# A change to a kernel

A Trainium2 kernel in raw Bass. Each change is traced through the code before it is run; then its result is given, and at the end why.

## The inputs

From the reference program:

~~~python
kernel_name = 'mk_conv_seq_d4_conv_nchw64_r4_9de1a8'
~~~

The reference program's inputs, by name, type and shape:

~~~text
x: float32 [8, 16, 64, 64]
L0_conv_ln_w: float32 [16]
L0_conv_ln_b: float32 [16]
L0_conv_w01: float32 [16, 1, 1, 7]
L0_conv_b01: float32 [16]
L0_conv_w11: float32 [16, 1, 1, 11]
L0_conv_b11: float32 [16]
L0_conv_w21: float32 [16, 1, 1, 21]
L0_conv_b21: float32 [16]
L0_conv_w02: float32 [16, 1, 7, 1]
L0_conv_b02: float32 [16]
L0_conv_w12: float32 [16, 1, 11, 1]
L0_conv_b12: float32 [16]
L0_conv_w22: float32 [16, 1, 21, 1]
L0_conv_b22: float32 [16]
L0_conv_proj_w: float32 [16, 16]
L0_conv_proj_b: float32 [16]
L1_conv_gauss_kernel: float32 [9, 9]
L1_conv_w1: float32 [16, 32]
L1_conv_b1: float32 [32]
L1_conv_w2: float32 [32, 1]
L1_conv_b2: float32 [1]
L2_conv_shift1: float32 [1, 16, 1, 1]
L2_conv_shift2: float32 [1, 16, 1, 1]
L2_conv_weight: float32 [16, 16, 3, 3]
L2_conv_w1: float32 [1, 16, 1, 1]
L2_conv_gamma: float32 [16]
L2_conv_beta: float32 [16]
L2_conv_running_mean: float32 [16]
L2_conv_running_var: float32 [16]
L3_conv_gauss_kernel: float32 [9, 9]
L3_conv_w1: float32 [16, 32]
L3_conv_b1: float32 [32]
L3_conv_w2: float32 [32, 1]
L3_conv_b2: float32 [1]
~~~

## The kernel

This version passes the check below. Parts that the changes do not touch are left out, as marked.

~~~python
from contextlib import ExitStack
import numpy as np
import concourse.bass as bass
from concourse import mybir
F32 = mybir.dt.float32
F32R = mybir.dt.float32r
ALU = mybir.AluOpType
ACT = mybir.ActivationFunctionType
P = 128
B, C, H, W = 8, 16, 64, 64
HEADS = 8
CP = C // HEADS
PIX = H * W
BANK = 512
ROWS = BANK // W
CHUNKS = PIX // BANK
PXT = PIX // P
KW = (21, 11, 7)
CENTRE = KW[0] // 2
BAND = H + W - 1
KG = 9
R = KG // 2
BLK = 8
PADDED = H + 2 * R
CB = W // BLK
RB = H // BLK
QC = 2 * BLK
HIDDEN = 32
HALF = B // 2
OFF_BAND = -1e34
TAPS = 9
LN_EPS = 1e-5
L2_EPS_SQ = 1e-24
NORM_EPS = 1e-5
VECS = ["ln_w", "ln_b", "proj_b", "shift1", "shift2", "gamma", "beta", "mean", "var", "w1",
        "g1_b1", "g1_b2", "g3_b1", "g3_b2"]
VEC = {name: i for i, name in enumerate(VECS)}
def spread(ap, shape):
    return ap.broadcast_to(list(shape))
def build(nc, d, band, out):
    keep = ExitStack()
    with keep:
        def sb(stack, name, shape):
            return stack.enter_context(nc.sbuf_tensor(name, shape, F32))
        def sem(name):
            return keep.enter_context(nc.semaphore(name))
        ident = sb(keep, "ident", [P, P])
        vec = sb(keep, "vec", [P, len(VECS)])
        pad_a = sb(keep, "pad_a", [P, PADDED, PADDED])
        ps = keep.enter_context(nc.psum_tensor("ps", [P, 8, BANK], F32))
        later = {}
        for name, shape in (("gmask", [P, 2, P]), ("outblk", [P, 2, 64]), ("hot", [P, 32]),
                            ("g1_gband", [P, 2, P]), ("g1_w1", [P, 2, P]), ("g1_w2", [P, 2, 32]),
                            ("g3_gband", [P, 2, P]), ("g3_w1", [P, 2, P]), ("g3_w2", [P, 2, 32]),
                            ("c_weight", [P, TAPS * P])):
            later[name] = (sb(keep, name, shape), sem(name + "_in"))
        with ExitStack() as l0:
            x0 = sb(l0, "x0", [P, PIX])
            xrow = sb(l0, "xrow", [P, HEADS, B, H])
            xcol = sb(l0, "xcol", [P, HEADS, B, W])
            toep = sb(l0, "toep", [P, 2, C, P])
            onehot = sb(l0, "onehot", [P, 8, 32])
            rn = sb(l0, "rn", [P, HEADS * 16])
            beta = sb(l0, "beta_o", [P, 2])
            projblk = sb(l0, "projblk", [P, P])
            const_in = sem("const_in")
            x_again = sem("x_again")
            with ExitStack() as ln:
                l0_norm(nc, sem, lambda n, s: sb(ln, n, s), d, ident, vec, pad_a, ps, x0,
                        xrow, xcol, toep, onehot, beta, projblk, const_in, later, band, x_again)
            o1c = sb(l0, "o1c", [P, HEADS, B, W])
            o2r = sb(l0, "o2r", [P, HEADS, B, H])
            with ExitStack() as cv:
                l0_conv(nc, sem, lambda n, s: sb(cv, n, s), ident, onehot, ps, xrow, xcol, toep, projblk,
                        beta, o1c, o2r, rn)
# ... lines 76 to 82 stand in the diff
                l0_attention(nc, sem, lambda n, s: sb(hd, n, s), ident, ps,
                             xrow, o1c, xcol, o2r, rn, attn_c, attn_r, after)
        pad_b = sb(keep, "pad_b", [P, PADDED, PADDED])
        norm = sb(keep, "norm", [P, 2])
        wb = keep.enter_context(nc.sbuf_tensor("wb", [P, TAPS, P], F32R))
        with ExitStack() as g:
            negative = sb(g, "negative", [P, TAPS * P])
            raw, raw_in = later["c_weight"]
            wb_ready = sem("wb_ready")
            blur(nc, sem, lambda n, s: sb(g, "g1_" + n, s), "g1", later, ident, vec, ps, pad_a, norm, pad_b, None, None,
                 beside=lambda dve: binary_weights(dve, raw, negative, wb, raw_in, wb_ready))
        with ExitStack() as c:
            binconv(nc, sem, lambda n, s: sb(c, n, s),
                    lambda n, s: c.enter_context(nc.sbuf_tensor(n, s, F32R)), vec, ps, wb, norm, pad_a, pad_b)
        with ExitStack() as g:
            blur(nc, sem, lambda n, s: sb(g, "g3_" + n, s), "g3", later, ident, vec, ps, pad_b, norm, None,
                 pad_a[:].rearrange("p h w -> p (h w)"), out)
def turned_view(lay):
    return lay[:].rearrange("p n b h -> p (n b h)").rearrange("p (m i) -> p m i", i=32)
def l0_norm(nc, sem, sb, d, ident, vec, pad_a, ps, x0, xrow, xcol, toep, onehot, beta,
            projblk, const_in, later, band, x_again):
    centre = sb("centre", [P, P])
    meansel = sb("meansel", [P, 32])
    var_row = sb("var_row", [P, 2 * BANK])
    taps = sb("taps", [2 * C, len(KW), BAND])
    windows = sb("windows", [P, 2, C, W])
    mask = sb("mask", [P, 2, 2])
    nb = len(KW) * C + 1
    bias_lhs = sb("bias_lhs", [nb, 2])
    bias_rhs = sb("bias_rhs", [nb, P])
    xc = sb("xc", [P, PIX])
    sq = sb("sq", [P, PIX])
    var = sb("var", [P, PXT * B])
    std = sb("std", [P, PXT * B])
    rstd = sb("rstd", [P, PXT, B])
    wide = sb("wide", [P, PXT, CP, B, HEADS])
    x_in = [sem(f"x_in{j}") for j in range(4)]
    centre_in = sem("centre_in")
    centred = sem("centred")
    xc_copied = sem("xc_copied")
    squared = sem("squared")
    bias_mm = sem("bias_mm")
    bias_read = sem("bias_read")
    zeroed = sem("zeroed")
    taps_in = sem("taps_in")
    taps_summed = sem("taps_summed")
    band_out = sem("band_out")
    windows_in = sem("windows_in")
    toep_ready = sem("toep_ready")
    var_mm = sem("var_mm")
    var_out = [sem(f"var_out{a}") for a in range(2)]
    var_turned = sem("var_turned")
    eps_added = sem("eps_added")
    rooted = sem("rooted")
    rstd_ready = sem("rstd_ready")
    rstd_wide = [sem(f"rstd_wide{cp}") for cp in range(CP)]
    rstd_spread = sem("rstd_spread")
    scaled = sem("scaled")
    normed = sem("normed")
    turned = sem("turned")
    evac_v = sem("evac_v")
    evac_s = sem("evac_s")
    CONSTS = 8
    with nc.Block() as block:
        @block.sync
        def _(sp):
            xv = d["x"].rearrange("b (n cp) h w -> cp b n (h w)", cp=CP)
            sp.dma_start(centre[:], d["centre"]).then_inc(centre_in, 16)
            for j in range(4):
                cols = slice(j * PIX // 4, (j + 1) * PIX // 4)
                for cp in range(CP):
                    sp.dma_start(x0[64 * cp:64 * cp + 64, cols],
                                 xv[cp].rearrange("b n f -> (b n) f")[:, cols]).then_inc(x_in[j], 16)
            sp.wait_ge(taps_summed, 2)
            sp.dma_start(band, taps[:, 0, :]).then_inc(band_out, 16)
            sp.wait_ge(band_out, 16)
            for t in range(2):
                for k in range(2):
                    src = bass.AP(tensor=band.tensor, offset=t * C * BAND, ap=[[1, W], [BAND, C], [1, W]])
                    part = slice(64 * k, 64 * k + 64) if t == 0 else slice(k, P, 2)
                    sp.dma_start(windows[part, t], src).then_inc(windows_in, 16)
            for name, (t, arrived) in later.items():
                sp.dma_start(t[:], d[name]).then_inc(arrived, 16)
            sp.wait_ge(centred, CHUNKS)
            sp.dma_start(x0[:], d["x"].rearrange("b c h w -> (b c) (h w)")).then_inc(x_again, 16)
        @block.gpsimd
        def _(pool):
# ... lines 170 to 172 left out
            pool.tensor_tensor(toep[:, 0].rearrange("p c (k w) -> p c k w", k=2),
                               spread(windows[:, 0, :, ::-1].unsqueeze(2), [P, C, 2, W]),
                               spread(mask[:, 0].unsqueeze(1).unsqueeze(3), [P, C, 2, W]), ALU.mult)\
# ... lines 176 to 181 left out
        def _(pe):
            pe.wait_ge(centre_in, 16)
            for j in range(CHUNKS):
                if j % 2 == 0:
                    pe.wait_ge(x_in[j // 2], 32)
                pe.matmul(ps[:, j, :], centre[:], x0[:, j * BANK:(j + 1) * BANK],
# ... lines 188 to 191 left out
            for a in range(2):
                pe.wait_ge(xc_copied, 6 + a)
                for q in range(4):
                    pe.wait_ge(squared, 4 * a + q + 1)
                    mm = pe.matmul(ps[32 * q:32 * q + 32, 5 + a, :], meansel[:],
                                   sq[:, BANK * (4 * a + q):BANK * (4 * a + q + 1)], start=True, stop=True)
                mm.then_inc(var_mm, 1)
            for a in range(2):
                pe.wait_ge(xc_copied, 1 + a)
                pe.wait_ge(var_out[a], 1)
                for c in range(4):
                    tr = pe.transpose(ps[:, a, P * c:P * c + P], var_row[:, BANK * a + P * c:BANK * a + P * c + P],
                                      ident[:])
                tr.then_inc(var_turned, 1)
            pe.wait_ge(bias_read, 1)
            for t in range(PXT):
                if t % 4 == 0:
                    for cp in range(CP):
                        pe.wait_ge(rstd_wide[cp], t // 4 + 1)
                tr = pe.transpose(ps[:, t // 4, P * (t % 4):P * (t % 4) + P],
                                  wide[:, t].rearrange("p c b n -> p (c b n)"), ident[:])
                if t % 4 == 3:
                    tr.then_inc(rstd_spread, 1)
            for base, lines in ((0, sq[:].rearrange("p (i m) -> p i m", m=P)),
                                (CHUNKS, sq[:].rearrange("p (m i) -> p i m", m=P))):
                for g in range(CHUNKS):
# ... lines 218 to 221 left out
                    for i in range(4):
                        tr = pe.transpose(ps[:, g, P * i:P * i + P], lines[:, 4 * g + i], ident[:])
                    tr.then_inc(turned, 1)
# ... lines 225 to 228 left out
        def widen(copy, j, cp):
            tiles = slice(4 * j, 4 * j + 4)
            copy(wide[:, tiles, cp], spread(rstd[:, tiles, :].unsqueeze(3), [P, 4, B, HEADS]))\
                .then_inc(rstd_wide[cp], 1)
        @block.scalar
        def _(act):
            act.dma_start(taps[:], d["taps"]).then_inc(taps_in, 16)
            for t, name in ((meansel, "meansel"), (ident, "ident"), (vec, "vec"), (bias_lhs, "bias_lhs"),
# ... lines 237 to 239 left out
            for j in range(CHUNKS):
# ... lines 241 to 248 left out
            for j in range(CHUNKS):
                widen(act.copy, j, 1)
            for j in range(CHUNKS):
                act.wait_ge(scaled, j + 1)
                act.activation(sq[:, j * BANK:(j + 1) * BANK], xc[:, j * BANK:(j + 1) * BANK],
                               ACT.Identity, bias=vec[:, VEC["ln_b"]:VEC["ln_b"] + 1],
                               scale=vec[:, VEC["ln_w"]:VEC["ln_w"] + 1]).then_inc(normed, 1)
            for lay, base in ((xrow, 0), (xcol, CHUNKS)):
                for g in range(1, CHUNKS, 2):
                    act.wait_ge(turned, base + g + 1)
                    act.copy(turned_out(lay, g), turned_in(g)).then_inc(evac_s, 1)
        @block.vector
        def _(dve):
            dve.wait_ge(taps_in, 16)
            for k in (1, 2):
                if k == 2:
                    dve.wait_ge(taps_summed, 1)
                dve.tensor_tensor(taps[:, 0], taps[:, 0], taps[:, k], ALU.add).then_inc(taps_summed, 1)
            for j in range(CHUNKS):
# ... lines 268 to 273 left out
            for a in range(2):
                dve.wait_ge(var_turned, a + 1)
                tiles = ps[:, a, :].rearrange("p (c q m) -> p q c m", c=4, q=4)[:, :, :, 0:B]
                dve.tensor_scalar(var[:].rearrange("p (a q c b) -> p a q c b", a=2, q=4, c=4)[:, a], tiles,
                                  LN_EPS, None, ALU.add).then_inc(eps_added, 1)
# ... lines 279 to 281 left out
            for j in range(CHUNKS):
                widen(dve.tensor_copy, j, 0)
            for j in range(CHUNKS):
# ... lines 285 to 287 left out
            for lay, base in ((xrow, 0), (xcol, CHUNKS)):
                for g in range(0, CHUNKS, 2):
                    dve.wait_ge(turned, base + g + 1)
                    dve.tensor_copy(turned_out(lay, g), turned_in(g)).then_inc(evac_v, 1)
def l0_conv(nc, sem, sb, ident, onehot, ps, xrow, xcol, toep, projblk, beta, o1c, o2r, rn):
    img = [sb(f"conv_img{t}", [P, H, W]) for t in range(2)]
    biased = sb("biased", [P, 4, BANK])
    sqs = sb("sqs", [P, HEADS, BANK])
    sums = sb("norm_sums", [P, BANK])
    nsq = sb("nsq", [P, HEADS, 4, HALF])
    root = sb("root", [P, HEADS * 16])
# ... lines 299 to 318 left out
    JOBS = 2 * CHUNKS
    TENSORS = ((xrow, 1, 0, 0), (o1c, 2, 0, 1), (xcol, 3, 1, 0), (o2r, 0, 1, 1))
    SUM_BANK, NORM_BANK = 6, 7
    STRIP = 16
    ON_POOL = (2, 5, 7)
    def lines(t, inner, strip, side):
        across, along = slice(STRIP * strip, STRIP * strip + STRIP), slice(32 * side, 32 * side + 32)
# ... lines 326 to 328 left out
    def wait_evacuated(eng, j, on_v, on_s):
        eng.wait_ge(on_v, j // 2 + 1)
        if j > 0:
            eng.wait_ge(on_s, (j + 1) // 2)
    with nc.Block() as block:
        @block.tensor
        def _(pe):
            for j in range(JOBS):
                t, n = divmod(j, HEADS)
                if j >= 4:
                    wait_evacuated(pe, j - 4, conv_v, conv_s)
                for cp in range(CP):
                    mm = pe.matmul(ps[:, j % 4, 256 * cp:256 * cp + 256], toep[:, t, CP * n + cp, :],
                                   channels(t, n)[:, cp], start=True, stop=True)
                mm.then_inc(conv_mm, 1)
            for j in range(JOBS):
                t, g = divmod(j, CHUNKS)
                if g == 0:
                    wait_evacuated(pe, (t + 1) * HEADS - 1, conv_v, conv_s)
# ... lines 348 to 351 left out
                for i in range(4):
                    mm = pe.transpose(ps[:, j % 4, P * i:P * i + P], turned_view(lay[t])[:, :, 4 * g + i], ident[:])
                mm.then_inc(turn_mm, 1)
            def norm_sums(i, half):
                heads = range(4 * half, 4 * half + 4)
                pe.wait_ge(squared_p, len(ON_POOL) * i + sum(m <= heads[-1] for m in ON_POOL))
                pe.wait_ge(squared_s, (HEADS - len(ON_POOL)) * i + sum(m not in ON_POOL for m in range(heads[-1] + 1)))
                for m in heads:
                    q = 32 * (m % 4)
                    mm = pe.matmul(ps[q:q + 32, SUM_BANK, :], onehot[:, 2 * TENSORS[i][1] + half, :], sqs[:, m, :],
                                   start=(i == 0 and half == 0), stop=(i == 3 and half == 1))
                mm.then_inc(summed, 1)
            for i, (_, _, t, inner) in enumerate(TENSORS):
                for g in range(CHUNKS):
                    j = CHUNKS * i + g
# ... lines 367 to 372 left out
                    strip, late = divmod(g, 2)
                    for cp in range(CP):
                        for side in range(2):
                            q = 64 * cp + 32 * side
                            mm = pe.matmul(ps[q:q + 32, j % 4, :],
                                           projblk[:, 64 * cp + 32 * late:64 * cp + 32 * late + 32],
                                           lines(t, inner, strip, side),
                                           start=True, stop=True)
                    mm.then_inc(proj_mm, 1)
# ... lines 382 to 386 left out
            for k in range(4):
                tr = pe.transpose(ps[:, NORM_BANK, P * k:P * k + P], sums[:, P * k:P * k + P], ident[:])
            tr.then_inc(nsq_mm, 1)
        @block.gpsimd
        def _(pool):
            for i in range(len(TENSORS)):
                pool.wait_ge(proj_out, CHUNKS * (i + 1))
# ... lines 394 to 398 left out
        def evacuate(eng, copy, odd, on_conv, on_turn):
            for j in range(odd, JOBS, 2):
                t, n = divmod(j, HEADS)
                eng.wait_ge(conv_mm, j + 1)
                copy(channels(t, n), ps[:, j % 4, :].rearrange("p (c b i) -> p c b i", c=CP, b=B))\
                    .then_inc(on_conv, 1)
            for j in range(odd, JOBS, 2):
                t, g = divmod(j, CHUNKS)
                eng.wait_ge(turn_mm, j + 1)
# ... lines 408 to 414 left out
        def _(act):
            def act_square(i, m):
                act.wait_ge(proj_out, CHUNKS * (i + 1))
# ... lines 418 to 422 left out
            for i, (_, _, t, _) in enumerate(TENSORS):
                for g in range(CHUNKS):
                    j = CHUNKS * i + g
# ... lines 426 to 428 left out
                    act.activation(biased[:, j % 4, :], ps[:, j % 4, :], ACT.Identity, bias=beta[:, t:t + 1],
                                   scale=1.0).then_inc(proj_biased, 1)
                    if i > 0 and g not in ON_POOL:
                        act_square(i - 1, g)
            for m in range(HEADS):
# ... lines 434 to 438 left out
        def _(dve):
            evacuate(dve, dve.tensor_copy, 0, conv_v, turn_v)
            for i, (dst, _, _, inner) in enumerate(TENSORS):
                for g in range(CHUNKS):
                    j = CHUNKS * i + g
                    strip, late = divmod(g, 2)
                    block = biased[:, j % 4, :].rearrange("p (a h q) -> p a h q", a=STRIP // 2, h=2) if inner == 0 else \
                        biased[:, j % 4, :].rearrange("p (a q h) -> p a h q", a=STRIP // 2, h=2)
                    dve.wait_ge(proj_biased, j + 1)
                    dve.transpose(dst[:, :, HALF * late:HALF * late + HALF, STRIP * strip:STRIP * strip + STRIP]
# ... lines 449 to 458 left out
def l0_attention(nc, sem, sb, ident, ps, o1r, o1c, o2c, o2r, rn, attn_c, attn_r, after):
    q1 = [sb(f"q1{s}", [P, B, H]) for s in range(2)]
    q2 = [sb(f"q2{s}", [P, B, W]) for s in range(2)]
    k1 = sb("k1", [P, B, H])
    k2 = sb("k2", [P, B, W])
# ... lines 464 to 466 left out
    V = H + 1
# ... lines 468 to 478 left out
    averaged = sem("averaged")
    attn_out = sem("attn_out")
    QUAD = [(64 * cp, 64 * cp + 64) for cp in range(CP)]
    NORM, SCORE, OUT = (0, 1), (2, 3), ((4, 5), (6, 7))
    def wait_apart(eng, semaphore, value):
        eng.wait_ge(semaphore, value)
        eng.nop(nofuse=True)
# ... lines 486 to 491 left out
    def spread_norms(pe, m, s, pair):
        if pair == 0:
            pe.wait_ge(rn_head, m + 1)
        for t in (2 * pair, 2 * pair + 1):
            if not (is0(m) and pair == 0):
                pe.wait_ge(unit, 4 * m + t - 1)
            for k in range(4):
                tr = pe.transpose(ps[:, NORM[t % 2], P * k:P * k + P],
                                  spread(rnh[s][:, 4 * t + k:4 * t + k + 1], [P, P]), ident[:])
            tr.then_inc(rn_spread, 1)
    def scores(pe, m, s):
        for t, (q, k) in enumerate(((q1[s], k1), (q2[s], k2))):
            pe.wait_ge(unit, 4 * m + 2 * t + 2)
            for b in range(B):
                for lo, hi in QUAD:
                    mm = pe.matmul(ps[lo:hi, SCORE[t], 64 * b:64 * b + 64], k[:, b, :], q[:, b, :],
                                   start=True, stop=True)
            mm.then_inc(score_mm, 1)
    def outputs(pe, m, s, t):
        wait_apart(pe, exped, 2 * m + t + 1)
        wait_apart(pe, v_head, 2 * m + t + 1)
        if not is0(m):
            wait_apart(pe, attn_out, 2 * m + t - 1)
        for first in range(2):
            for b0 in range(B // 2):
                for i, (b, bank) in enumerate(((b0, OUT[t][0]), (b0 + 4, OUT[t][1]))):
                    lo, hi = QUAD[first ^ i]
                    mm = pe.matmul(ps[lo:hi, bank, V * b0:V * b0 + V], e[t][lo:hi, b, :],
                                   v[s][t][lo:hi, b, :], start=True, stop=True)
        mm.then_inc(av_mm, 1)
    def pe_head(pe, m, s, more):
        scores(pe, m, s)
        for t in range(2):
            if more:
                spread_norms(pe, m + 1, 1 - s, t)
            outputs(pe, m, s, t)
    def values(act, m, s):
        for t, src in enumerate((o1c, o2r)):
            if not (isinstance(m, int) and m < 2):
                act.wait_ge(av_mm, 2 * (m - 2) + t + 1)
            act.copy(v[s][t][:, :, 0:H], head(src, m).rearrange("p (b h) -> p b h", b=B)).then_inc(v_head, 1)
    def act_head(act, m, s, more):
        for t in range(2):
            act.wait_ge(score_mm, 2 * m + t + 1)
            act.activation(flat(e[t]), ps[:, SCORE[t], :], ACT.Exp).then_inc(exped, 1)
        if more:
            values(act, m + 1, 1 - s)
    def normalise(dve, m, s, pair):
        dst = ((q1[s], k1), (q2[s], k2))[pair]
        src = ((o2r, o1r), (o1c, o2c))[pair]
        if not (isinstance(m, int) and m < 2):
            dve.wait_ge(attn_out, 2 * (m - 2) + 2)
        for i in range(2):
            t = 2 * pair + i
            dve.wait_ge(rn_spread, 4 * m + t + 1)
            dve.tensor_tensor(flat(dst[i]), head(src[i], m), ps[:, NORM[i], :], ALU.mult).then_inc(unit, 1)
    def finish(dve, m, s, t):
        sums = ps[:, OUT[t][0]:OUT[t][1] + 1, 0:HALF * V].rearrange("p k (b c) -> p k b c", c=V)
        dve.wait_ge(av_mm, 2 * m + t + 1)
        if not is0(m):
            dve.wait_ge(averaged, 2 * m + t - 1)
        dve.reciprocal(rz[t][:].rearrange("p (k b) -> p k b", k=2), sums[:, :, :, H]).then_inc(rz_ready, 1)
        dve.wait_ge(rz_ready, 2 * m + t + 1)
        if not is0(m):
            dve.wait_ge(attn_out, 2 * m + t - 1)
        dve.tensor_tensor(mean[t][:].rearrange("p (k b) h -> p k b h", k=2), sums[:, :, :, 0:H],
                          spread(rz[t][:].rearrange("p (k b) -> p k b", k=2).unsqueeze(3), [P, 2, HALF, H]),
                          ALU.mult).then_inc(averaged, 1)
        dve.wait_ge(averaged, 2 * m + t + 1)
        dst = (attn_c, attn_r)[t][:, :, bass.ds(m, 1), :].rearrange("p b o h -> p b (o h)")
        dve.tensor_tensor(dst, mean[t][:], (q2, q1)[t][s][:], ALU.add).then_inc(attn_out, 1)
    def dve_head(dve, m, s, more):
        for t in range(2):
            if more:
                normalise(dve, m + 1, 1 - s, t)
            finish(dve, m, s, t)
    def norms(pool, m, s):
        if not (isinstance(m, int) and m < 2):
            pool.wait_ge(rn_spread, 4 * (m - 1))
        pool.tensor_copy(rnh[s][:], rn[:, bass.ds(16 * m, 16)]).then_inc(rn_head, 1)
    def pool_head(pool, m, s, more):
        if more:
            norms(pool, m + 1, 1 - s)
    def heads_of(eng, head_steps):
        for m in range(2):
            head_steps(eng, m, m, True)
        with eng.Fori(0, 2) as i:
            for p in range(2):
                head_steps(eng, 2 * i + 2 + p, p, True)
        for m in range(HEADS - 2, HEADS):
            head_steps(eng, m, m % 2, m + 1 < HEADS)
# ... lines 583 to 588 stand in the diff
        def _(pe):
            for pair in range(2):
# ... lines 591 to 608 stand in the diff
            for s in range(2):
# ... lines 610 to 621 stand in the diff
    columns = attn_c[:].rearrange("p (q b) n w -> p q w (b n)", q=2)
    rows = attn_r[:].rearrange("p (q b) n h -> p q h (b n)", q=2)
    HALF_H, HALF_W, STRIP = H // 2, W // 2, 16
# ... lines 625 to 677 stand in the diff
        return sem_(f"{tag}_{name}")
    names = (tag + "_w1", tag + "_w2", tag + "_gband", "gmask", "hot")
    w1, w2, gband_in, gmask, hot = (later[name][0] for name in names)
    arrived = [later[name][1] for name in names]
    gband = sb("exponents", [P, 2, P])
    hid = [[sb(f"hid{s}{i}", [P, CB, BLK, BLK]) for i in range(2)] for s in range(2)]
    relu = sb("relu", [P, BANK])
    sm = [sb(f"sm{i}", [P, 4 * 4 * B]) for i in range(2)]
    scl = [sb(f"scl{i}", [P, 4, 4 * B]) for i in range(2)]
    diag = [[sb(f"diag{s}{h}", [P, 16, 32]) for h in range(2)] for s in range(2)]
    MX = C + 1
    xt = [sb(f"xt{g}", [P, CB, B, MX]) for g in range(RB + 1)]
    wgt = [[sb(f"wgt{s}{h}", [P, 2, 2, 2, 16, 32]) for h in range(2)] for s in range(2)]
    swung = [sb(f"swung{h}", [P, 16, 32]) for h in range(2)]
    rz = [sb(f"rzb{h}", [P, 16]) for h in range(2)]
    mix = sb("mix", [P, 16, 32])
    low = [sb(f"low{s}", [P, BANK]) for s in range(2)]
    stats = sb("stats", [P, RB, 6])
    mv = sb("mv", [P, 2])
    std = sb("stdb", [P, 2])
    shift = sb("shift", [P, 1])
    band_ready = sem("band_ready")
    ones_set = sem("ones_set")
    hid_mm = sem("hid_mm")
    hid_out = [sem(f"hid_out{i}") for i in range(2)]
    ks_mm = sem("ks_mm")
    relu_out = sem("relu_out")
    ks_turned = sem("ks_turned")
    small = sem("small")
    diag_ready = sem("diag_ready")
    staged = sem("staged")
    xt_mm = sem("xt_mm")
    xt_out_s = sem("xt_out_s")
    xt_out_v = sem("xt_out_v")
    logit = sem("logit")
    weight = sem("weight")
    blurred = sem("blurred")
    swung_out = sem("swung_out")
    rz_ready = sem("rz_ready")
    mixed = sem("mixed")
    low_ready = sem("low_ready")
    enhanced = sem("enhanced")
    stat = sem("stat")
    tail = sem("tail")
    rooted = sem("rooted")
    finished = [sem(f"finished{k}") for k in range(2)]
    stored = sem("stored")
    KS_BANK, XT_BANK, O_BANK = (4, 5), (6, 7), (6, 7)
    BATCH = 4
    XT_ON_ACT = 3
    def pixel_rows(r):
        return pad[:, BLK * r + R:BLK * r + R + BLK, R:R + W]
    def pair(n):
        return 2 * (n % 3)
    def pe_hidden(pe, r):
        if r >= 2:
            for i in range(2):
                pe.wait_ge(hid_out[i], r - 1)
        for i in range(2):
            part = slice(64 * i, 64 * i + 64)
            pe.matmul(ps[:, 2 * (r % 2) + i, :], w1[part, i, :],
                      pad[part, BLK * r + R:BLK * r + R + BLK, R:R + W], start=True, stop=True).then_inc(hid_mm, 1)
    def hid_in(r, i):
        return ps[:, 2 * (r % 2) + i, :].rearrange("p (r k c) -> p r k c", r=BLK, k=CB)
    def hid_to(r, i):
        return hid[r % 2][i][:].rearrange("p k r c -> p r k c")
    def act_hidden(act, r):
        act.wait_ge(hid_mm, 2 * r + 1)
        if r >= 2:
            act.wait_ge(ks_mm, r - 1)
        act.activation(hid_to(r, 0), hid_in(r, 0), ACT.Relu, bias=vec[:, VEC[tag + "_b1"]:VEC[tag + "_b1"] + 1],
                       scale=1.0).then_inc(hid_out[0], 1)
    def dve_hidden(dve, r):
        dve.wait_ge(hid_mm, 2 * r + 2)
        if r >= 2:
            dve.wait_ge(ks_mm, r - 1)
        dve.tensor_scalar(hid_to(r, 1), hid_in(r, 1), vec[:, VEC[tag + "_b1"]:VEC[tag + "_b1"] + 1], 0.0,
                          ALU.add, ALU.max).then_inc(hid_out[1], 1)
    def pe_ks(pe, r):
        for i in range(2):
            pe.wait_ge(hid_out[i], r + 1)
        for i in range(2):
            for k in range(4):
                px = hid[r % 2][i][:, 2 * k:2 * k + 2].rearrange("p t r c -> p (t r c)")
                mm = pe.matmul(ps[32 * k:32 * k + 32, KS_BANK[r // BATCH], P * (r % BATCH):P * (r % BATCH) + P],
                               w2[:, i, :], px, start=(i == 0), stop=(i == 1))
        mm.then_inc(ks_mm, 1)
    def dve_relu(dve, part):
        dve.wait_ge(ks_mm, BATCH * (part + 1))
        if part:
            dve.wait_ge(ks_turned, part)
        dve.tensor_scalar(relu[:], ps[:, KS_BANK[part], :], vec[:, VEC[tag + "_b2"]:VEC[tag + "_b2"] + 1],
                          0.0, ALU.add, ALU.max).then_inc(relu_out, 1)
    def pe_ks_turn(pe, part):
        pe.wait_ge(relu_out, part + 1)
        for k in range(BATCH):
            tr = pe.transpose(ps[:, KS_BANK[part], P * k:P * k + P], relu[:, P * k:P * k + P], ident[:])
        tr.then_inc(ks_turned, 1)
    def dve_small(dve, part):
        dve.wait_ge(ks_turned, part + 1)
        ks = ps[:, KS_BANK[part], :].rearrange("p (q m) -> p q m", m=32)[:, :, 0:B]
        dve.tensor_scalar(sm[0][:].rearrange("p (q b) -> p q b", b=B), ks, 20.0, 1.0, ALU.mult, ALU.add)\
            .then_inc(small, 1)
        dve.wait_ge(small, 3 * part + 1)
        dve.tensor_tensor(sm[1][:], sm[0][:], sm[0][:], ALU.mult).then_inc(small, 1)
        dve.wait_ge(small, 3 * part + 2)
        dve.reciprocal(scl[part][:].rearrange("p r q -> p (r q)"), sm[1][:]).then_inc(small, 1)
    def tile(g):
        spare = wgt[1][g // 4 % 2][:].rearrange("p t v u a n -> p (t v u a n)")
        return spare[:, 1024 * (g % 4):1024 * (g % 4) + 1024].rearrange("p (k r c) -> p k r c", k=CB, r=BLK)
    def pool_stage(pool, g):
        if g == 8:
            pool.wait_ge(xt_mm, 2)
        for odd in range(2):
            cols = pad[:, BLK * g:BLK * g + BLK, BLK * odd:BLK * odd + W]
            pool.tensor_copy(tile(g).rearrange("p (k o) r c -> p o k r c", o=2)[:, odd],
                             cols.rearrange("p r (k c) -> p k r c", c=QC)).then_inc(staged, 1)
    def xt_evacuated(eng, g, k):
        if k == 0 and g < XT_ON_ACT:
            eng.wait_ge(xt_out_s, g + 1)
        else:
            eng.wait_ge(xt_out_v, g + 1 if g < XT_ON_ACT else XT_ON_ACT + 2 * (g - XT_ON_ACT) + k + 1)
    def pe_xt(pe, g):
        pe.wait_ge(staged, 2 * g + 2)
        for k in range(2):
            if g > 0:
                xt_evacuated(pe, g - 1, k)
            for j in range(4):
                cb = 4 * k + j
                tr = pe.transpose(ps[:, XT_BANK[k], P * j:P * j + P],
                                  tile(g)[:, cb].rearrange("p r c -> p (r c)"), ident[:])
            tr.then_inc(xt_mm, 1)
    def xt_copy(eng, copy, g, k, done):
        eng.wait_ge(xt_mm, 2 * g + k + 1)
        copy(xt[g][:, 4 * k:4 * k + 4, :, 0:C],
             ps[:, XT_BANK[k], :].rearrange("p (k b m) -> p k b m", k=4, b=B)).then_inc(done, 1)
    def pe_fill(pe, f):
# ... lines 815 to 819 left out
        for g in range(4):
            part = slice(32 * g, 32 * g + 32)
            mm = pe.matmul(ps[:, pair(2 * f + g // 2) + g % 2, :], gband[part, t, :],
                           diag[r % 2][h][part].rearrange("p a n -> p (a n)"), start=True, stop=True)
        mm.then_inc(logit, 1)
    def act_weight(act, n):
# ... lines 826 to 829 left out
        act.activation(wgt[r % 2][h][:, t, parity].rearrange("p u a n -> p (u a n)"),
                       ps[:, pair(n):pair(n) + 2, :].rearrange("p u n -> p (u n)"), ACT.Exp).then_inc(weight, 1)
    def pe_blur(pe, r, h, parity):
# ... lines 833 to 838 left out
        for k in range(4):
            cb = 2 * k + parity
            for t in range(2):
                for j in range(4):
                    mm = pe.matmul(ps[32 * j:32 * j + MX, O_BANK[h], 64 * cb:64 * cb + 64],
                                   xt[r + t][:, cb, 2 * j + h, :], wgt[r % 2][h][:, t, parity, :, 4 * k + j, :],
                                   start=(t == 0), stop=(t == 1))
        if parity == 1:
            mm.then_inc(blurred, 1)
# ... lines 848 to 858 left out
    def dve_low(dve, r):
# ... lines 860 to 862 left out
        dve.transpose(low[r % 2][:], mix[:].rearrange("p a n -> p (a n)")).then_inc(low_ready, 1)
    def pool_enhance(pool, r):
        pool.wait_ge(low_ready, r + 1)
        rows = pixel_rows(r).rearrange("p r (k c) -> p r k c", c=BLK)
        pool.tensor_tensor(rows, rows, low[r % 2][:].rearrange("p (k r c) -> p r k c", k=CB, r=BLK), ALU.add)\
# ... lines 868 to 878 left out
    def quarter(j):
        return (pad[:, R + 16 * j:R + 16 * j + 16, R:R + W],
                result[:, j * PIX // 4:(j + 1) * PIX // 4].rearrange("p (h w) -> p h w", w=W))
    with nc.Block() as block:
        @block.sync
        def _(sp):
            if out is not None:
                for j in range(4):
                    sp.wait_ge(finished[j % 2], j // 2 + 1)
                    cols = slice(j * PIX // 4, (j + 1) * PIX // 4)
# ... lines 889 to 891 left out
        def _(pool):
# ... lines 893 to 912 left out
        def _(pe):
# ... lines 914 to 943 left out
        def _(act):
# ... lines 945 to 952 left out
            if out is not None:
                act.wait_ge(tail, 5)
                for j in range(1, 4, 2):
                    rows, dst = quarter(j)
                    act.activation(dst, rows, ACT.Identity, bias=shift[:, 0:1], scale=norm[:, 1:2])\
                        .then_inc(finished[1], 1)
        @block.vector
        def _(dve):
            for a in arrived[2:4]:
                dve.wait_ge(a, 16)
            for r in range(BATCH):
                dve_hidden(dve, r)
                if r == 0:
                    dve.scalar_tensor_tensor(out=gband[:].rearrange("p t m -> p (t m)"),
                                             in0=gband_in[:].rearrange("p t m -> p (t m)"), scalar=-4.5,
                                             in1=gmask[:].rearrange("p t m -> p (t m)"),
                                             op0=ALU.mult, op1=ALU.add).then_inc(band_ready, 1)
# ... lines 970 to 995 left out
            dve.tensor_scalar(std[:, 0:1], mv[:, 1:2], NORM_EPS, None, ALU.add).then_inc(tail, 1)
# ... lines 997 to 1013 left out
def binconv(nc, sem_, sb, sbr, vec, ps, wb, norm, pad, pad_to):
    def sem(name):
        return sem_("c_" + name)
# ... lines 1017 to 1023 left out
    shift_map = sb("shift_map", [P, ROWS + 2, W])
    bn = sb("bn", [P, 4])
    resid = [sb(f"resid{s}", [P, ROWS, W]) for s in range(2)]
    lin = [sb(f"lin{s}", [P, ROWS, W]) for s in range(2)]
# ... lines 1028 to 1038 left out
    col = lambda name: vec[:, VEC[name]:VEC[name] + 1]
    TAP_BANK = 7
    def piece_rows(g):
        return (0 if g == 0 else ROWS * g + 2), ROWS * g + ROWS + 2
    def piece(t, g, off=0):
        first, last = piece_rows(g)
        return t[:, off + first:off + last, off:off + HALO]
    def fresh(g):
        first, last = max(0, piece_rows(g)[0] - 1), min(H, piece_rows(g)[1] - 1)
        return pad[:, R + first:R + last, R:R + W]
    def chunk(t, g):
        return t[:, R + ROWS * g:R + ROWS * g + ROWS, R:R + W]
    with nc.Block() as block:
        @block.tensor
        def _(pe):
            for g in range(CHUNKS):
# ... lines 1055 to 1058 left out
                for t in range(TAPS):
                    dh, dw = t // 3, t % 3
                    for part in (high, rest):
                        mm = pe.matmul(ps[:, g % 4, :], wb[:, t, :],
                                       part[:, ROWS * g + dh:ROWS * g + dh + ROWS, dw:dw + W],
                                       start=(k == 0), stop=(k == 2 * TAPS - 1))
                        k += 1
                mm.then_inc(conv_mm, 1)
                if g == 0:
                    for t in range(TAPS):
                        mm = pe.matmul(ps[:, TAP_BANK, 2 * t:2 * t + 2], wb[:, t, :].bitcast(F32),
                                       vec[:, VEC["shift1"]:VEC["shift1"] + 2], start=True, stop=True)
                    mm.then_inc(tap_mm, 1)
        @block.scalar
        def _(act):
            for g in range(CHUNKS):
                act.wait_ge(normed, g + 1)
                act.copy(piece(high, g), piece(pad, g, R - 1)).then_inc(rounded, 1)
# ... lines 1077 to 1080 left out
        def _(dve):
# ... lines 1082 to 1084 left out
            def rest_of(g):
                dve.wait_ge(rounded, g + 1)
                dve.tensor_tensor(piece(rest, g), piece(pad, g, R - 1), piece(high, g).bitcast(F32),
                                  ALU.subtract).then_inc(split, 1)
            dve.tensor_scalar(bn[:, 2:3], col("var"), NORM_EPS, None, ALU.add).then_inc(bn_step, 1)
# ... lines 1090 to 1100 left out
            dve.scalar_tensor_tensor(out=bn[:, 1:2], in0=col("w1"), scalar=1.0, in1=bn[:, 0:1],
                                     op0=ALU.add, op1=ALU.mult).then_inc(bn_step, 1)
# ... lines 1103 to 1108 left out
            dve.scalar_tensor_tensor(out=tapk[:].rearrange("p r c -> p (r c)"), in0=taps[:, 1],
                                     scalar=col("w1"), in1=tap1[:], op0=ALU.mult, op1=ALU.add)\
                .then_inc(map_step, 1)
            step = 2
            for src, dst in ((lambda i: tapk[:, :, i], lambda i: colk[:, :, i]),
                             (lambda i: colk[:, i, :], lambda i: edge[:, i, :])):
                dve.wait_ge(map_step, step)
                dve.tensor_tensor(dst(0), src(1), src(2), ALU.add).then_inc(map_step, 1)
                dve.tensor_tensor(dst(2), src(0), src(1), ALU.add).then_inc(map_step, 1)
                dve.wait_ge(map_step, step + 2)
                dve.tensor_tensor(dst(1), dst(2), src(2), ALU.add).then_inc(map_step, 1)
# ... lines 1120 to 1123 left out
            dve.tensor_scalar(ef, ef, bn[:, 0:1], bn[:, 2:3], ALU.mult, ALU.add).then_inc(map_step, 1)
            dve.wait_ge(map_step, step + 1)
            first = step + 1
            for rows, cls in ((slice(0, 1), 0), (slice(1, ROWS + 1), 1), (slice(ROWS + 1, ROWS + 2), 2)):
                n = rows.stop - rows.start
                for cols, ccls in ((slice(0, 1), 0), (slice(1, W - 1), 1), (slice(W - 1, W), 2)):
# ... lines 1130 to 1132 left out
            for g in range(CHUNKS):
                if g + 3 < CHUNKS:
                    normalise(g + 3)
                if g + 2 < CHUNKS:
                    rest_of(g + 2)
                if g == 0:
                    dve.wait_ge(map_step, first + 9)
                if g >= 2:
                    dve.wait_ge(lin_ready, g - 1)
                at = 0 if g == 0 else 2 if g == CHUNKS - 1 else 1
                dve.tensor_tensor(resid[g % 2][:], chunk(pad, g), shift_map[:, at:at + ROWS], ALU.add)\
# ... lines 1144 to 1148 left out
                dve.scalar_tensor_tensor(out=lin[g % 2][:].rearrange("p r w -> p (r w)"), in0=ps[:, g % 4, :],
                                         scalar=bn[:, 1:2], in1=resid[g % 2][:].rearrange("p r w -> p (r w)"),
                                         op0=ALU.mult, op1=ALU.add).then_inc(lin_ready, 1)
# ... lines 1152 to 1156 left out
def shape_constants():
    ident = np.eye(P, dtype=np.float32)
    plane_b = (np.arange(P) // HEADS) % B
    same = plane_b[:, None] == plane_b[None, :]
    centre = (ident - same / C).astype(np.float32)
# ... lines 1162 to 1166 left out
    inside = (u >= 0) & (u < KG) & (v >= 0) & (v < KG)
    u, v, inside = (pixel_first(x) for x in (u, v, inside))
    gmask = np.where(inside, 0.0, OFF_BAND).astype(np.float32)
# ... lines 1170 to 1173 left out
    return {"ident": ident, "centre": centre, "meansel": meansel,
            "onehot": onehot, "mask": mask, "gmask": gmask, "hot": hot}, (u, v, inside)
def lay_out(i):
    a, (u, v, inside) = shape_constants()
    part = np.arange(P)
    plane_cp, plane_b, plane_n = part // 64, (part // HEADS) % B, part % HEADS
    chan = CP * plane_n + plane_cp
    own_b, own_c = np.divmod(part, C)
    f = {k: np.asarray(x) for k, x in i.items()}
    a["x"] = f["x"]
    vec = np.zeros((P, len(VECS)), np.float32)
    for name, src in (("ln_w", "L0_conv_ln_w"), ("ln_b", "L0_conv_ln_b"), ("proj_b", "L0_conv_proj_b"),
# ... lines 1186 to 1189 left out
        vec[:, VEC[name]] = f[src].reshape(C)[chan if name.startswith("ln") else own_c]
    for tag, lay in (("g1", "L1_conv_"), ("g3", "L3_conv_")):
        vec[:, VEC[tag + "_b1"]] = f[lay + "b1"][part % HIDDEN]
        vec[:, VEC[tag + "_b2"]] = f[lay + "b2"][0]
        w1 = np.zeros((P, 2, HALF, HIDDEN), np.float32)
        w1[part, own_b // HALF, own_b % HALF] = f[lay + "w1"][own_c]
        a[tag + "_w1"] = w1.reshape(P, 2, P)
        w2 = np.zeros((P, 2, 32), np.float32)
        for i in range(2):
            w2[part, i, HALF * i + part // HIDDEN] = f[lay + "w2"][part % HIDDEN, 0]
        a[tag + "_w2"] = w2
        g = np.zeros((P, 2, P), np.float32)
        g[inside] = f[lay + "gauss_kernel"][u[inside], v[inside]]
        a[tag + "_gband"] = g
    a["vec"] = vec
    taps = np.zeros((2, len(KW), C, BAND), np.float32)
    for t in range(2):
        for k, width in enumerate(KW):
            first = W - 1 - width // 2
            taps[t, k, :, first:first + width] = f[f"L0_conv_w{2 - k}{t + 1}"].reshape(C, width)
    a["taps"] = taps.transpose(0, 2, 1, 3).reshape(2 * C, len(KW), BAND)
    one = np.ones(1, np.float32)
# ... lines 1212 to 1215 left out
    same = plane_b[:, None] == plane_b[None, :]
# ... lines 1217 to 1220 left out
    outblk = np.zeros((CP, 2, 32, 2, HALF, C), np.float32)
    for cp in range(CP):
        for k in range(2):
            for q in range(32):
                outblk[cp, k, q, k, q // HEADS] = pw[:, CP * (q % HEADS) + cp]
    a["outblk"] = outblk.reshape(P, 2, 64)
# ... lines 1227 to 1232 left out
def kernel(**inputs):
# ... lines 1234 to 1238 left out
    out = nc.dram_tensor("out", (B, C, H, W), F32, kind="ExternalOutput").ap()
# ... lines 1240 to 1243 left out
~~~

## The check

Each version is built for the chip and then run in the instruction-level simulator with its race detector on. The run must end, and the outputs must be finite and agree with the reference within bounds. A version can fail by a data race, a semaphore race, a deadlock, NaN or inf, wrong values, a read of memory that it has not written, or a refusal by the build. The simulator fills memory that was never written with NaN and refuses most reads of bytes that still belong to an earlier tile.

## Change 1, to the kernel above

~~~diff
--- before.py
+++ after.py
@@ -76,7 +76,7 @@
             attn_c = sb(l0, "attn_c", [P, B, HEADS, W])
             attn_r = sb(l0, "attn_r", [P, B, HEADS, H])
             with ExitStack() as hd:
-                after = l0_out(sem, lambda n, s: sb(hd, n, s), vec, ps, x0, x_again, attn_c, attn_r,
+                after = l0_out(sem, lambda n, s: sb(hd, n, s), vec, ps, ident, x0, x_again, attn_c, attn_r,
                                later["outblk"], pad_a,
                                [t[:].rearrange("p n b h -> p (n b h)").rearrange("p (q a l) -> p q a l", q=2, l=32)
                                 for t in (xrow, xcol)])
@@ -583,6 +583,8 @@
     def wait_attention(eng, t):
         eng.wait_ge(unit, 4 * HEADS)
         eng.wait_ge(attn_out, 2 * HEADS - 1 + t)
+    def wait_sums(eng, t):
+        eng.wait_ge(averaged, 2 * HEADS - 1 + t)
     out_tensor, out_scalar, out_vector = after
     with nc.Block() as block:
         @block.tensor
@@ -591,18 +593,18 @@
                 spread_norms(pe, 0, 0, pair)
             pe.wait_ge(ones_set, 2 * 2)
             heads_of(pe, pe_head)
-            out_tensor(pe, wait_attention)
+            out_tensor(pe, wait_attention, wait_sums)
         @block.scalar
         def _(act):
             values(act, 0, 0)
             heads_of(act, act_head)
-            out_scalar(act, wait_attention)
+            out_scalar(act, wait_attention, wait_sums)
         @block.vector
         def _(dve):
             for pair in range(2):
                 normalise(dve, 0, 0, pair)
             heads_of(dve, dve_head)
-            out_vector(dve, wait_attention)
+            out_vector(dve, wait_attention, wait_sums)
         @block.gpsimd
         def _(pool):
             norms(pool, 0, 0)
@@ -610,12 +612,13 @@
                 for t in range(2):
                     pool.memset(v[s][t][:, :, H:V], 1.0).then_inc(ones_set, 1)
             heads_of(pool, pool_head)
-def l0_out(sem, sb, vec, ps, x0, x_again, attn_c, attn_r, out_weights, pad, turned):
+def l0_out(sem, sb, vec, ps, ident, x0, x_again, attn_c, attn_r, out_weights, pad, turned):
     bias2 = sb("bias2", [P, 1])
     cols_turned = sem("o_cols_turned")
     rows_turned = sem("o_rows_turned")
     projected = sem("o_projected")
-    added = sem("o_added")
+    biased_s = sem("o_biased_s")
+    biased_v = sem("o_biased_v")
     bias2_ready = sem("o_bias2")
     outblk, outblk_in = out_weights
     turned_c, turned_r = turned
@@ -625,53 +628,74 @@
     def corner(g):
         strip, right = divmod(g, 2)
         return STRIP * strip, HALF_W * right, strip // 2, right
-    def on_tensor(pe, wait_attention):
-        def project(g):
-            top, left, low, right = corner(g)
+    def patch(image, g):
+        top, left, _, _ = corner(g)
+        return image[:].rearrange("p (h w) -> p h w", w=W)[:, top:top + STRIP, left:left + HALF_W]
+    def inside(g):
+        top, left, _, _ = corner(g)
+        return pad[:, R + top:R + top + STRIP, R + left:R + left + HALF_W]
+    def on_tensor(pe, wait_attention, wait_sums):
+        def tile(cp, k, g, moving, stop):
+            part = slice(64 * cp + 32 * k, 64 * cp + 32 * k + 32)
+            for q in range(2):
+                mm = pe.matmul(ps[64 * q:64 * q + 64, g, :], outblk[part, k, :], moving(part, q),
+                               start=False, stop=stop)
+            return mm
+        def column_tile(cp, g):
+            top, left, low, _ = corner(g)
             first = top - HALF_H * low
-            for q in range(2):
-                pe.matmul(ps[64 * q:64 * q + 64, g, :], outblk[:, low, :],
-                          turned_c[:, q, left:left + HALF_W, first:first + STRIP].rearrange("p w h -> p h w"),
-                          start=True, stop=False)
-            for q in range(2):
-                mm = pe.matmul(ps[64 * q:64 * q + 64, g, :], outblk[:, right, :],
-                               turned_r[:, q, top:top + STRIP, :], start=False, stop=True)
-            mm.then_inc(projected, 1)
+            tile(cp, low, g, lambda part, q: turned_c[part, q, left:left + HALF_W, first:first + STRIP]
+                 .rearrange("p w h -> p h w"), False)
+        def row_tile(cp, g):
+            top, _, _, right = corner(g)
+            return tile(cp, right, g, lambda part, q: turned_r[part, q, top:top + STRIP, :], cp != cp_first(g))
+        def cp_first(g):
+            return g // 2 % 2
+        pe.wait_ge(x_again, 16)
+        for g in range(CHUNKS):
+            if g == 4:
+                wait_sums(pe, 0)
+            if g == 6:
+                wait_sums(pe, 1)
+            pe.matmul(ps[:, g, :], ident[:], patch(x0, g), start=True, stop=False)
         pe.wait_ge(outblk_in, 16)
-        pe.wait_ge(cols_turned, 2 * 4)
-        for g in range(CHUNKS):
-            if g % 2 == 0:
-                pe.wait_ge(rows_turned, 2 * (g // 2) + 2)
-            project(g)
-    def on_scalar(act, wait_attention):
+        for right in range(2):
+            pe.wait_ge(cols_turned, 4 * right + 4)
+            for turn in range(2):
+                for strip in (0, 1, 2, 3):
+                    g = 2 * strip + right
+                    column_tile(cp_first(g) ^ turn, g)
+        for pair in range(2):
+            pe.wait_ge(rows_turned, 4 * pair + 4)
+            for turn in range(2):
+                for g in range(4 * pair, 4 * pair + 4):
+                    mm = row_tile(cp_first(g) ^ turn, g)
+                    if turn == 1:
+                        mm.then_inc(projected, 1)
+    def on_scalar(act, wait_attention, wait_sums):
         wait_attention(act, 0)
-    def on_vector(dve, wait_attention):
+        act.wait_ge(bias2_ready, 1)
+        for g in (0, 1, 2, 3, 4, 6):
+            act.wait_ge(projected, g + 1)
+            act.activation(inside(g), ps[:, g, :].rearrange("p (h w) -> p h w", w=HALF_W), ACT.Identity,
+                           bias=bias2[:, 0:1], scale=1.0).then_inc(biased_s, 1)
+    def on_vector(dve, wait_attention, wait_sums):
         pb = vec[:, VEC["proj_b"]:VEC["proj_b"] + 1]
         dve.tensor_tensor(bias2[:], pb, pb, ALU.add).then_inc(bias2_ready, 1)
-        dve.wait_ge(bias2_ready, 1)
         wait_attention(dve, 1)
         for j in range(4):
             for q in range(2):
                 part = slice(STRIP * j, STRIP * j + STRIP)
                 dve.transpose(turned_c[:, q, part], columns[:, q, part]).then_inc(cols_turned, 1)
-        def add(g):
-            top, left, low, right = corner(g)
-            dve.wait_ge(projected, g + 1)
-            dve.scalar_tensor_tensor(
-                out=pad[:, R + top:R + top + STRIP, R + left:R + left + HALF_W],
-                in0=ps[:, g, :].rearrange("p (h w) -> p h w", w=HALF_W), scalar=bias2[:, 0:1],
-                in1=x0[:].rearrange("p (h w) -> p h w", w=W)[:, top:top + STRIP, left:left + HALF_W],
-                op0=ALU.add, op1=ALU.add).then_inc(added, 1)
-        dve.wait_ge(x_again, 16)
         for j in range(4):
             for q in range(2):
                 part = slice(STRIP * j, STRIP * j + STRIP)
                 dve.transpose(turned_r[:, q, part], rows[:, q, part]).then_inc(rows_turned, 1)
-            if j > 0:
-                add(2 * j - 2)
-                add(2 * j - 1)
-        add(CHUNKS - 2)
-        add(CHUNKS - 1)
+        dve.wait_ge(bias2_ready, 1)
+        for g in (5, 7):
+            dve.wait_ge(projected, g + 1)
+            dve.tensor_scalar(inside(g), ps[:, g, :].rearrange("p (h w) -> p h w", w=HALF_W), bias2[:, 0:1], None,
+                              ALU.add).then_inc(biased_v, 1)
     return on_tensor, on_scalar, on_vector
 def blur(nc, sem_, sb, tag, later, ident, vec, ps, pad, norm, to_clear, result, out, beside=None):
     def sem(name):
~~~

### Trace

1. Hunks in order.
- Hunk 1: `ident` is passed to `l0_out`.
- Hunk 2: new `wait_sums(eng, t)` on `averaged`, value `2 * HEADS - 1 + t`.
- Hunk 3: `wait_sums` is handed to the three `out_*` functions.
- Hunk 4: `added` is replaced by `biased_s` and `biased_v`.
- Hunk 5, PE: eight identity matmuls put `x0` into banks 0 to 7 with `start=True`; the projections become 32-row matmuls (`part`) with `start=False`, columns first, then rows; `projected` moves.
- Hunk 5, ACT: new activations from banks 0, 1, 2, 3, 4, 6 into `pad`.
- Hunk 5, DVE: `add` and `wait_ge(x_again, 16)` go; `tensor_scalar` from banks 5 and 7; the `bias2_ready` wait moves down.

2. Are the banks free when the identity matmuls write them? Before the change, `cols_turned` closed this, since it follows `wait_attention(dve, 1)`. Now each bank stands alone.
- Banks 0, 1 (`NORM`): the last readers are `normalise` for head 7, raising `unit` to 32. `scores(pe, 7)` waits `unit >= 4*7 + 2 + 2 = 32`. Closed on PE before the seeds.
- Banks 2, 3 (`SCORE`): the last readers are the Exp activations, `exped` 15 and 16. `outputs(pe, 7, s, t)` waits `exped >= 15`, then 16.
- Banks 4, 5 (`OUT[0]`): readers in `finish(7, t=0)` are the reciprocal and the multiply. `averaged` counts one per `finish`, so (7,0) gives 15; `wait_sums(pe, 0)` waits 15 at g = 4. The reciprocal is complete earlier: `dve.wait_ge(rz_ready, 2 * m + t + 1)` precedes the multiply.
- Banks 6, 7: `wait_sums(pe, 1)` waits 16 at g = 6, the final count. `averaged` has one incrementing engine.
- The last PE writes of `outputs` go to banks 4 to 7 and lie behind `av_mm`, `averaged`. All eight banks are covered.

3. The moved read of `x0`. The writer is the SP reload, `.then_inc(x_again, 16)`, a single DMA in the `l0_norm` block; PE now has `pe.wait_ge(x_again, 16)` before the first seed. The layout is `(b c) (h w)`, and `patch(x0, g)` is the slice the old `in1` used: 16 rows × 32 columns = 512 fp32, one bank. `ident[:]` is 128×128 fp32 in SBUF and was already read by PE in this block. DVE no longer reads `x0`, so its dropped wait guards nothing.

4. Accumulation flags. Each bank gets one `start=True` over 128 partitions × 512 columns, so every bit is set and later `start=False` matmuls add. The Trainium skill, "PSUM — Partial Sum Buffer", gives the identity matmul with `first_mm` as the way to seed a nonzero value. No other `start=True` touches these banks afterwards. `stop` is `cp != cp_first(g)`, true only on turn 1 of the rows, for both `q`: the last write to each partition half, the second of them the matmul that raises `projected`.

5. Is the sum unchanged? `outblk[cp, k, q, k, ...] = pw[...]` makes `outblk[:, k, :]` nonzero only on partitions `64*cp + 32*k` to +32, for cp = 0, 1. The old K=128 matmul therefore equals the two K=32 matmuls over `part`, and `turn` 0 and 1 run both `cp` for every g, in columns (`k = low`) and rows (`k = right`). Stationary and moving operands start at the same partition, 0, 32, 64 or 96; the output starts at 0 or 64. The total is x + columns + rows, with `bias2` added on evacuation, as before.

6. Waits on the transposes. `cols_turned` counts 2 per j, and j covers w in 16j..16j+16. `right = 0` reads w 0..32 and needs 4; `right = 1` reads 32..64 and needs 8; the wait is `4 * right + 4`. For rows, pair 0 has strips 0, 1 (h 0..32), count 4; pair 1 needs 8. Both match. `outblk_in` is still waited before the first `tile`.

7. Do different row tiles write one bank unsynchronised? The same PSUM page warns that two TensorE writes from different row tiles into one bank × quadrant at once collide, and that software must order them. Row groups, by hand:
- Columns, `right = 0`, turn 0: g0 cp0 low0 row 0; g2 cp1 low0 row 64; g4 cp0 low1 row 32; g6 cp1 low1 row 96.
- Turn 1: g0 row 64; g2 row 0; g4 row 96; g6 row 32.
- Bank 0 thus receives row 0 (matmuls 1, 2) and row 64 (matmuls 9, 10), on the same partitions, with no semaphore between.
The Trainium skill, "TensorE: Matmul & The Clock Gate", states that matmuls start and end in program order and that different row groups run concurrently. On row 64 itself, g2's matmuls 3, 4 run between: matmul 9 shares its row group with them, and they end after matmuls 1, 2. Bank 2: rows 64 then 0, separated by matmuls 9, 10 on row 0 only partly, since those end after 3, 4 by end order. Bank 4: row 96 matmul follows g6's row 96 pair, which ends after g4's. Bank 6: row 32 turn 1 follows g4's turn 0 pair on row 32, which ends before g6's turn 0 pair; here the same-row argument gives no cover, and only four intervening matmuls and queue distance separate them.

8. Correction for bank 2 and the row phase. Bank 2 does close: matmul 11 follows matmul 10 on row 0, and 10 ends after 4. Bank 6: turn 1 starts after matmul 13 has started, which needed row 96 free, that is g6's turn 0 pair through the array. It closes by start order. Rows, pair 0, turn 0: g0 row 0, g1 row 32, g2 row 64, g3 row 96; turn 1: g0 row 64, g1 row 96, g2 row 0, g3 row 32. g0 follows g2 on row 64; g1 follows g3 on row 96; g2 and g3 start after g1's turn 1, hence after all of turn 0. Pair 1 repeats this. Every change of row tile on a bank has a same-row matmul between; column-to-row changes also pass the `rows_turned` waits. The printed `outputs` uses the same alternation (`QUAD[first ^ i]`), though with neighbours of its own; how the simulator judges this distance is not printed.

9. Evacuation. `projected` rises in order g = 0..7, so `g + 1` names bank g. ACT reads banks 0 to 3 while PE writes 4 to 7; bank 4 is read at count 5 while PE still writes 5, 6, 7. ACT and DVE never share a bank. `inside(g)` regions are disjoint. `bias2` is read by ACT after `bias2_ready >= 1`, and by DVE after its own wait, with one increment only. Both engines may read PSUM, and the `tensor_scalar` has one PSUM input. `added` had no waiter; `blur` is a later block. No wait cycle: `averaged` 16 precedes the transposes on DVE.

10. Forecast. No certain fault was found in values, counts or bank handover. The riskiest new access is the second row tile adding into a bank, spaced by `column_tile(cp_first(g) ^ turn, g)` so that a matmul on the same row group intervenes; next is the seed into banks 6 and 7, closed by `wait_sums(pe, 1)`. A bank conflict report from step 7 remains possible, but a pass is expected.

Verdict before the run: it passes the check (chance of passing: 66 in 100).

### Result

The version failed with a data race.

~~~text
PsumBankConflict: PSUM bank conflict (core 0): PE WRITE(ps) and the earlier PE WRITE(ps) both use PSUM bank 0, partitions 0-31, and nothing orders them: the earlier instruction is PE instruction #1030 and engine PE is only synchronized with PE instructions through #1021. PSUM collision: two Tensor Engine matmuls from different row tiles (stationary operands at SBUF partitions 0 and 64, tiling mode 32x64) write the same PSUM bank quadrant (partitions 0-63 and 0-63) without ordering. The PE array runs different row tiles of one tiling mode concurrently; on trn2 this is NRT error 1004 (PSUM_COLLISION) at 4 or more fp32 columns per matmul and silently wrong sums at 1-2 columns.
Prior Instruction I-1794 :  PE Matmult wait:S[o_cols_turned]>=4 out=[dt.float32@ps_set:[[4096, 64], [1, 512]]] in=[dt.float32@xrow_set:[[4096, 32], [1, 16], [32, 32]], dt.float32@outblk_set:[[128, 32], [1, 64]]] start_tensor_calc=False stop_tensor_calc=False tile_size=(32, 64) tile_position=(0, 0) 
Current Instruction I-1802 :  PE Matmult out=[dt.float32@ps_set:[[4096, 64], [1, 512]]] in=[dt.float32@xrow_set+262144:[[4096, 32], [1, 16], [32, 32]], dt.float32@outblk_set+8192:[[128, 32], [1, 64]]] start_tensor_calc=False stop_tensor_calc=False tile_size=(32, 64) tile_position=(64, 0) 
~~~

## Trying a fix

Step 7 names the fault: bank 0 written from row 0 (#1030, I-1794), then row 64 (I-1802), PE synchronized only through #1021. Step 8's order of starts supplies no wait. A repair needs PE to await completion between turns, and between the column and row phases.

~~~diff
--- before.py
+++ after.py
@@ -618,4 +618,5 @@
     rows_turned = sem("o_rows_turned")
     projected = sem("o_projected")
+    tiled = sem("o_tiled")
     biased_s = sem("o_biased_s")
     biased_v = sem("o_biased_v")
@@ -645,5 +646,5 @@
             top, left, low, _ = corner(g)
             first = top - HALF_H * low
-            tile(cp, low, g, lambda part, q: turned_c[part, q, left:left + HALF_W, first:first + STRIP]
+            return tile(cp, low, g, lambda part, q: turned_c[part, q, left:left + HALF_W, first:first + STRIP]
                  .rearrange("p w h -> p h w"), False)
         def row_tile(cp, g):
@@ -663,14 +664,20 @@
             pe.wait_ge(cols_turned, 4 * right + 4)
             for turn in range(2):
+                if turn == 1:
+                    pe.wait_ge(tiled, 2 * right + 1)
                 for strip in (0, 1, 2, 3):
                     g = 2 * strip + right
-                    column_tile(cp_first(g) ^ turn, g)
+                    mm = column_tile(cp_first(g) ^ turn, g)
+                mm.then_inc(tiled, 1)
         for pair in range(2):
             pe.wait_ge(rows_turned, 4 * pair + 4)
             for turn in range(2):
+                pe.wait_ge(tiled, 4 + pair + turn)
                 for g in range(4 * pair, 4 * pair + 4):
                     mm = row_tile(cp_first(g) ^ turn, g)
                     if turn == 1:
                         mm.then_inc(projected, 1)
+                if turn == 0:
+                    mm.then_inc(tiled, 1)
     def on_scalar(act, wait_attention, wait_sums):
         wait_attention(act, 0)
~~~

The column turns raise `tiled` to 4 and the two row turns 0 to 6. Waits of 1 and 3, then 4, 5, 5 and 6, each count every increment issued before them, so each change of row tile on a bank follows a completed turn. One semaphore is added and no SBUF. PE waits only for matmuls already issued, so no wait cycle arises. A later fault in the evacuation, not reached before, is the remaining risk. Chance of passing: 88 in 100.

The patched version passed the check.

The run confirms that the waits on `tiled` order each change of row tile on a bank; the patched version was not run on a chip. The fault is cured. Count 5 before pair 1, turn 0 adds no order, since PE had already waited for it. What is given up is overlap across turns: `g` 0 waits for the whole previous turn, not its own bank alone. No other printed place shows the slip.

## Why change 1 failed

The rule is in the Trainium skill, "PSUM — Partial Sum Buffer": different row tiles may not access the same PSUM bank at the same time, and software must synchronise them. Before the change `project` used `outblk[:, low, :]` over all 128 partitions, so it had no row tiles. PE matmuls end in program order, so an increment on the last matmul covers the turn. Whether this spacing overlaps on a chip is not known.

The trace in hindsight. Step 7 had the pair and the rule, and step 8 closed it with "Every change of row tile on a bank has a same-row matmul between". Step 7 had already used that argument for banks 0 and 4, and step 10 rested its expected pass on the spacing. Step 7 also miscounted bank 6: six matmuls (9 to 14), not four, lie between its two pairs.

Steps 7 and 8 also put matmuls 9 and 10 on row 0, but `cp_first(0) ^ 1` is 1, so they are on row 64. No row 0 matmul lies between bank 2's two column pairs, and no row 32 matmul between bank 6's. In the row phase `g` 2 and 3 have no matmul on the later tile's row (0 and 32) between their turns either, so the quoted sentence of step 8 does not hold for the later tile's row.

The argument took a later matmul on a row group to start only once the earlier ones there had drained. The Trainium skill, "TensorE: Matmul & The Clock Gate", gives an order of starts and an order of ends, and says that the drain of one matmul overlaps the fill of the next. The column loop `for turn in range(2)` had no `then_inc` and no wait, which settled it.

Step 8 also counted a wait that gives no such order: "column-to-row changes also pass the `rows_turned` waits". DVE raises `rows_turned`, which says nothing of the completion of PE's column matmuls; the patched version waits there for count 4 of `tiled`. `outputs` was no precedent: `lo:hi` slices both operand and output, so its row tiles write different output partitions.

To carry over. When matmuls from different row tiles of one tiling mode write the same PSUM bank and quadrant, check that at each change of row tile there a PE wait (directly or through an engine that waited for it) or an explicit drain covers the completion of the earlier tile's matmuls; queue distance or an intervening matmul on the same row group is not a stated ordering.
